# A change to a kernel

A Trainium2 kernel in raw Bass. Each change is traced through the code before it is run; then its result is given, and at the end why.

## The inputs

The reference program's inputs, by name, type and shape:

~~~text
x: float32 [4, 256, 256]
ctx_1024: float32 [4, 4096, 256]
mask_BxS2_bk0: bool [4, 4096]
L0_xattn_g1: float32 [256]
L0_xattn_b1: float32 [256]
L0_xattn_g2: float32 [256]
L0_xattn_b2: float32 [256]
L0_xattn_Wq: float32 [256, 1024]
L0_xattn_Wkv: float32 [256, 2048]
L0_xattn_Wout: float32 [1024, 256]
L0_attn_Wq: float32 [256, 256]
L0_attn_bq: float32 [256]
L0_attn_Wk: float32 [2, 256, 256]
L0_attn_bk: float32 [2, 256]
L0_attn_Wv: float32 [2, 256, 256]
L0_attn_bv: float32 [2, 256]
L0_attn_Wo: float32 [256, 256]
L0_attn_bo: float32 [256]
L0_attn_ln_g: float32 [256]
L0_attn_ln_b: float32 [256]
L0_ffn_Wqkv: float32 [6, 256, 3072]
L0_ffn_q_scale: float32 [6, 64]
L0_ffn_k_scale: float32 [6, 64]
L0_ffn_Wo: float32 [6, 1024, 256]
L0_ffn_ln_g: float32 [6, 256]
L0_ffn_ln_b: float32 [6, 256]
L0_ffn_W1: float32 [6, 256, 1364]
L0_ffn_b1: float32 [6, 1364]
L0_ffn_W2: float32 [6, 682, 256]
L0_ffn_b2: float32 [6, 256]
~~~

## The kernel

This version passes the check below. Parts that the changes do not touch are left out, as marked.

~~~python
import itertools
from contextlib import ExitStack
import concourse.bass as bass
import numpy as np
from concourse import mybir
F32 = mybir.dt.float32
F32R = mybir.dt.float32r
I32 = mybir.dt.int32
U8 = mybir.dt.uint8
ALU = mybir.AluOpType
ACT = mybir.ActivationFunctionType
AX = mybir.AxisListType
P = 128
B, T, D = 4, 256, 256
S = 4096
# ... lines 16 to 19 left out
KD = D // P
CHUNK = 256
# ... lines 22 to 24 left out
LAYERS = 6
FF = int(D * 4 * 2 / 3)
FM = (FF + P - 1) // P
# ... lines 28 to 33 left out
WINDOW = 64
LH, LD = 16, 16
EPS = 1e-5
HIGH, LOW = 0, 1
PARTS = ((HIGH, HIGH), (LOW, HIGH), (HIGH, LOW))
WIDE_PARTS = ((HIGH, HIGH), (HIGH, LOW), (LOW, HIGH))
FAR = 3.0e38
# ... lines 41 to 54 left out
V_FG, V_FB, V_B1A, V_B1G = 0, 2, 4, 4 + FM
KINDS = 4 + 2 * FM
ROWS = R_LAYER + KINDS * LAYERS
def constants():
# ... lines 59 to 72 left out
    scale = base[None, :] ** ((t - T // 2) / np.float32(WINDOW // 2))[:, None]
    scale = np.concatenate([scale, scale], -1).astype(np.float32)
    sign = np.where(np.arange(DH) < DH // 2, -1.0, 1.0).astype(np.float32)
    both = [(np.cos(freqs) * s, np.sin(freqs) * sign * s) for s in (-np.float32(QK_SCALE) * scale, 1.0 / scale)]
# ... lines 77 to 94 left out
LINEAR_COUNTS = ("xn_ready", "xnT_full", "xnT_done", "q_full", "q_done", "kv_full", "kv_done",
                 "state_full", "state_done", "out_full", "yn_ready", "ynT_full", "ynT_done", "x_full", "x_done")
LAYER_COUNTS = ("w_high", "w_low", "xT_high", "vec_done", "tables_done", "xT_full", "xT_done", "qkv_full", "qkv_done", "square_done",
# ... lines 98 to 104 stand in the diff
        self.ctx = ctx
        self.x_moved = self.sem("x_moved")
        self.dve_held, self.held = self.sem("dve_held"), self.sem("held")
        with ExitStack() as shared:
            self.x = self.sb("x_all", [P, B * TT, D], ctx=shared)
        first = self.sb("w1_high0", [P, W1_COLS], F32R)
        self.xnT_high = self.sb("xnT_high", [P, KD, T], F32R)
        self.sb("x_rest", [P, B * TT * D - W1_COLS - KD * T])
        self.w1_high = [first]
# ... lines 114 to 122 left out
        for kk in reversed(range(KD)):
# ... lines 124 to 142 left out
        self.w_high = self.sb("w_high", [P, KD, 3 * INNER], F32R)
        with ExitStack() as shared:
            self.w_raw = self.sb("w_raw", [P, KD, 3 * INNER], F32, shared)
        self.w_low = self.sb("w_low", [P, KD, 3 * INNER], F32R)
# ... lines 147 to 149 left out
        self.w1_low = self.sb("w1_low", [P, KD, W1_COLS], F32R)
# ... lines 151 to 195 left out
def cross_attention(k):
    nc, io = k.nc, k.io
    k.place_linear_weights()
    U = 16
    RING = 4
    ON_ACT = 4
    with ExitStack() as ctx:
        sb = lambda name, shape, dt=F32: k.sb(name, shape, dt, ctx)
        with ExitStack() as shared:
            first = lambda name, shape, dt=F32: k.sb(name, shape, dt, shared)
# ... lines 206 to 226 left out
        bias = sb("bias", [P, CHUNK])
# ... lines 228 to 254 left out
        ps = k.banks("ps_cross", ctx)
# ... lines 256 to 268 left out
        any_out, any_in, words_in, wkv_loaded, w_high, w_split = (
            sem(n) for n in ("any_out", "any_in", "words_in", "wkv_loaded", "w_high", "w_split"))
        ctx_in, chunk_mask_in, bias_done = sem("ctx_in"), sem("chunk_mask_in"), sem("bias_done")
        ln_var, ln_rstd, xn_ready = sem("ln_var"), sem("ln_rstd"), sem("xn_ready")
# ... lines 273 to 297 left out
        def _(sp):
# ... lines 299 to 320 left out
            for kind, src in sources:
                r, at = kind * LAYERS, shifted.get(kind, 0)
                sp.dma_start(layer_rows[r:r + LAYERS, at:at + src.shape[1]], src).then_inc(layer_rows_in, 16)
# ... lines 324 to 582 left out
        def _(act):
# ... lines 584 to 615 left out
            def exps(u, pair):
                for h in (2 * pair, 2 * pair + 1):
                    for t in range(TT):
                        ins = act.activation(prob[:, t, h, :], prob[:, t, h, :], ACT.Exp, bias=new_top[:, t, h:h + 1],
                                             scale=-1.0, accum_out=chunk_sum[:, t, h:h + 1])
                ins.then_inc(p_ready, 2)
            def probs_out(u, pair):
                for t in range(KT):
                    act.wait_ge(pT_full, u + 2 * pair + t + 1)
                    act.activation(probT[:, pair % RING, t, :], ps[:, TURN + t, :], ACT.Copy).then_inc(pT_done, 1)
# ... lines 626 to 705 left out
        def _(dve):
# ... lines 707 to 791 left out
            def minima(u, pair, key_bias, banks=PAIR_SCORE):
                dve.wait_ge(s_full, u + 2 * (pair + 1))
                hold(dve, dve_held)
                for t in range(TT):
                    for i in range(2):
                        h = 2 * pair + i
                        ins = dve.tensor_tensor_reduce(
                            out=prob[:, t, h, :], in0=ps[:, banks[pair % 2] + i, t * CHUNK:(t + 1) * CHUNK], in1=key_bias,
                            scale=1.0, scalar=FAR, op0=ALU.add, op1=ALU.min, accum_out=chunk_top[:, t, h:h + 1])
# ... lines 801 to 817 left out
            def probs_out(u, pair):
                if pair < ON_ACT:
                    dve.wait_ge(pT_full, u + 2 * pair + 2)
                    return
                dve.wait_ge(pT_done, u + 2 * ON_ACT)
                dve.wait_ge(o_full, u + 4 * ((pair - RING) // 2 + 1))
                for t in range(KT):
                    dve.wait_ge(pT_full, u + 2 * pair + t + 1)
                    dve.tensor_copy(probT[:, pair % RING, t, :], ps[:, TURN + t, :]).then_inc(pT_done, 1)
# ... lines 827 to 852 left out
            def normalise(ch, u, turn, part):
# ... lines 854 to 860 left out
                dve.tensor_tensor(to_head, o[:, :, cols].rearrange("p t (h d) -> p t h d", d=DH),
                                  rtotal[:, :, heads].unsqueeze(3).broadcast_to([P, TT, 8, DH]), ALU.mult).then_inc(fin_ready, 1)
            def add_x(turn):
                for t in range(TT):
                    dve.wait_ge(x_full, turn * 2 + t + 1)
                    xt = k.x[:, (turn - 1) * TT + t, :]
                    dve.tensor_tensor(xt, ps[:, OUT + t, 0:D], xt, ALU.add).then_inc(x_done, 1)
            lat_out(chain, 1, SCORE)
            for kk in range(KD):
                dve.wait_ge(w_high, kk + 1)
# ... lines 871 to 918 left out
            def batch(turn):
                bits = attended(dve, turn - 1)
                def step(c):
# ... lines 922 to 924 left out
                    dve.tensor_scalar(bias[:, :], chunk_mask[:, :], -1.0, -FAR, ALU.add, ALU.mult).then_inc(bias_done, U)
# ... lines 926 to 1014 left out
        def _(pool):
# ... lines 1016 to 1021 left out
            def root(ln, n):
                pool.wait_ge(ln_var, ln + 1)
                pool.tensor_tensor(rstd[:, 0:n], var[:, 0:n], half[:, 0:n], ALU.pow).then_inc(ln_rstd, 1)
# ... lines 1025 to 1059 left out
            for kk in range(KD):
                pool.wait_ge(w_high, KD + kk + 1)
# ... lines 1062 to 1107 left out
def linear_parts(k, ps, y_out, sb):
    io = k.io
    U = 16
# ... lines 1111 to 1115 left out
    xnT = sb("lin_xnT", [P, KD, T])
# ... lines 1117 to 1134 left out
    ln_var, ln_rstd, dve_step, half_set = (sem(f"lin_{n}") for n in ("ln_var", "ln_rstd", "dve_step", "half_set"))
# ... lines 1136 to 1147 left out
    def tensor(pe):
        def turn_xn(u, b):
# ... lines 1150 to 1156 left out
            ins.then_inc(xnT_full, U)
        def queries(u):
            pe.wait_ge(xnT_done, u + U)
# ... lines 1160 to 1164 left out
        def keys_values(u, j):
            s, t = divmod(j, TT)
            if j == 0:
                pe.wait_ge(xnT_done, u + U)
# ... lines 1169 to 1210 left out
    def scalar(act):
        def xn_out(u):
            act.wait_ge(xnT_full, u + U)
            act.wait_ge(kv_full, u)
            act.wait_ge(q_full, u)
            act.activation(xnT[:, :, :], ps[:, TURN, :].rearrange("p (k t) -> p k t", k=KD), ACT.Copy).then_inc(xnT_done, U)
        def queries_out(u):
            act.wait_ge(q_full, u + U)
            act.wait_ge(out_full, u)
            for m in range(KD):
                ins = act.activation(qT[:, m, :], ps[:, QUERY, m * T:(m + 1) * T], ACT.Identity,
                                     bias=k.cols[:, R_BQ + m:R_BQ + m + 1], scale=1.0)
            ins.then_inc(q_done, U)
        def yn_out(u):
            act.wait_ge(ynT_full, u + U)
            act.wait_ge(x_full, u)
            for kk in range(KD):
                ins = act.activation(ynT[:, kk, :], ps[:, TURN_Y, kk * T:(kk + 1) * T], ACT.Identity,
                                     bias=k.cols[:, R_LB + kk:R_LB + kk + 1], scale=k.cols[:, R_LG + kk:R_LG + kk + 1])
            ins.then_inc(ynT_done, U)
        return xn_out, queries_out, yn_out
    def vector(dve):
        ch = Chain(dve, dve_step)
        xt = lambda b, t: k.x[:, b * TT + t, :]
        def moments(src, kind):
# ... lines 1236 to 1243 left out
            dve.tensor_scalar(var[:, kind, :], mv[:, kind, :, 1], EPS, None, ALU.add).then_inc(ln_var, 1)
        def normal(src, dst, n, kind):
            dve.wait_ge(ln_rstd, n + 1)
# ... lines 1247 to 1253 left out
        def keys_values_out(u, j):
# ... lines 1255 to 1259 left out
            dve.tensor_tensor(kv[:, s, t, :, :].rearrange("p n c -> p (n c)"), ps[:, KV + j % 2, :],
                              bkv[:, s, :, :].rearrange("p n c -> p (n c)"), ALU.add).then_inc(kv_done, 4)
        def states_out(u):
# ... lines 1263 to 1267 left out
            dve.tensor_tensor(state[:, :, :], ps[:, STATE, KD * P:2 * KD * P].rearrange("p (m e) -> p m e", m=KD),
                              state0[:, :, :], ALU.mult).then_inc(st_done, U)
# ... lines 1270 to 1281 left out
        def add_out(u, b):
            both = k.x[:, b * TT:(b + 1) * TT, :]
            dve.wait_ge(x_full, u + U)
            dve.tensor_tensor(both, ps[:, X, :].rearrange("p (t c) -> p t c", t=TT), both, ALU.add).then_inc(x_done, U)
# ... lines 1286 to 1288 left out
        def first_y(b, n):
            normal(lambda t: xt(b, t), lambda t: k.y[:, b * TT + t, :], n, SUM_Y).then_inc(y_out, U)
        return moments_x, normal_x, keys_values_out, states_out, moments_out, normal_out, add_bias, add_out, moments_y, first_y
    def gpsimd(pool):
# ... lines 1293 to 1296 left out
        def root(n, kind):
            pool.wait_ge(ln_var, n + 1)
            pool.tensor_tensor(rstd[:, kind, :], var[:, kind, :], half[:, :], ALU.pow).then_inc(ln_rstd, 1)
        return begin, root
    return sync, tensor, scalar, vector, gpsimd, (SUM_X, SUM_OUT, SUM_Y)
def local_layers(k):
    nc = k.nc
    k.place_layer_weights()
    U = 16
    LAYER = B * U
    SLOTS = 12
# ... lines 1308 to 1313 stand in the diff
        wqk_in, wv_in, wo_in, w1_in, w2_in, b2_in, scale_in = k.wqk_in, k.wv_in, k.wo_in, k.w1_in, k.w2_in, k.b2_in, k.scale_in
        cos = sb("cos", [P, TT, 2, DH])
        sin = sb("sin", [P, TT, 2, DH])
        vec = sb("vec", [P, KINDS])
# ... lines 1318 to 1331 left out
        late = sb("late", [P, B * TT, P])
# ... lines 1333 to 1336 left out
        ps = k.banks("ps_loc", ctx)
        y_out = k.layer_counts[-1]
# ... lines 1339 to 1345 left out
        with ExitStack() as shared:
            xnT = k.sb("xnT_loc", [P, KD, T], F32, shared)
        xnT_parts = (k.xnT_high, sb("xnT_low", [P, KD, T], F32R))
# ... lines 1349 to 1355 left out
        DENSE, WIDE_OUT, FFN_OUT, TURN, OUT = 0, 2, 3, 6, 7
        TURN_QK = (4, 5, 2, 3)
        XN_TURN, X_TURN, FIRST_X = 4, 5, DENSE + 1
# ... lines 1359 to 1367 left out
        sem = k.sem
        zeros_set = sem("zeros_set")
# ... lines 1370 to 1376 stand in the diff
        late_in = [sem(f"late_in{b}") for b in range(B)]
        x_sum, out_done = sem("x_sum"), sem("out_done")
        late_full, f2_half, x_mid, edge_set = sem("late_full"), sem("f2_half"), sem("x_mid"), sem("edge_set")
# ... lines 1380 to 1388 left out
        def after_piece(h):
            return h + 1 if h < PIECES - 1 else LAYER
        block = ctx.enter_context(nc.Block())
        @block.sync
        def _(sp):
# ... lines 1394 to 1396 left out
            def shift(L, b):
                sp.wait_ge(y_mid, L + U * (b + 1))
                sp.dma_start(late[1:P, b * TT:(b + 1) * TT, :], k.y[0:P - 1, b * TT:(b + 1) * TT, P:D]).then_inc(late_in[b], 16)
                sp.dma_start(late[0:1, b * TT + 1, :], k.y[P - 1:P, b * TT, P:D]).then_inc(late_in[b], 16)
# ... lines 1401 to 1404 left out
            def widening_weights(L, i):
                sp.wait_ge(f_full, L)
                k.load_layer_weights(sp, i, "w1")
            def narrowing_weights(L, i):
                sp.wait_ge(b2_done, L)
                k.load_bias(sp, i)
                sp.wait_ge(f2_full, L)
                k.load_layer_weights(sp, i, "w2")
            def park_x():
                sp.wait_ge(y_out, 2 * LAYER)
                sp.dma_start(out_dram, k.x[:, :, :]).then_inc(k.x_moved, 16)
            def fetch_x():
                sp.wait_ge(k.x_moved, X_PARKED)
                sp.wait_ge(qkv_full, (LAYERS + 1) * LAYER)
# ... lines 1419 to 1457 left out
        def _(pe):
            def turn_x(a, b, now=None):
                pe.wait_ge(y_out, a + U)
# ... lines 1461 to 1471 left out
            def project(a, b, j):
                if j == 0:
                    pe.wait_ge(xT_done, a + U)
                    pe.wait_ge(u_done, a - 2 * U)
                if b == 0 and (j < 4 or j in (8, 9)):
                    pe.wait_ge(w_low, a + after_piece(2 * (j if j < 4 else j - 4) + 1))
# ... lines 1478 to 1486 left out
            def turn_qk(a, first, turned):
# ... lines 1488 to 1490 left out
                for g in range(8):
# ... lines 1492 to 1496 left out
                    if g == 3 and not first:
                        pe.wait_ge(y_out, a - U + LAYER)
# ... lines 1499 to 1548 left out
            def project_out(a, b):
# ... lines 1550 to 1557 left out
                ins.then_inc(y_full, U)
            def turn_xn(f, a):
                pe.wait_ge(xn_done, f + U)
                pe.wait_ge(s_read, a + 2 * RING)
                for kk in range(KD):
                    for t in range(TT):
                        ins = pe.transpose(ps[:, XN_TURN, kk * T + t * P:kk * T + (t + 1) * P],
                                           xn[:, t, kk * P:(kk + 1) * P], k.ident)
                ins.then_inc(xnT_full, U)
            def widen(a, b, m, ahead):
# ... lines 1568 to 1574 stand in the diff
                    pe.wait_ge(qkv_done, a + 2 * U + (SLOTS - 1 if m == 0 else U))
                if m >= 2:
                    pe.wait_ge(u_done, a + m - 1)
                for part in range(2 if m < FM - 1 else 1):
                    col = part * GATE_MAIN + FAT[m]
                    for n, (px, pw) in enumerate(WIDE_PARTS):
                        if m == 0 and px == LOW:
                            pe.wait_ge(xnT_done, a + U)
                        for kk in range(KD):
                            ins = pe.matmul(ps[:, DENSE + m % 2, part * T:(part + 1) * T], w1_parts[pw][kk][:, col:col + P],
                                            xnT_parts[px][:, kk, :], start=n + kk == 0,
                                            stop=n + kk == len(WIDE_PARTS) + KD - 2)
                ins.then_inc(f_full, 1 if m < FM - 1 else U - FM + 1)
            def narrow(a, b, before_last=False):
                if b == 0:
                    pe.wait_ge(w2_in, a + LAYER)
                pe.wait_ge(u_done, a + U)
# ... lines 1592 to 1597 left out
                ins.then_inc(f2_full, U)
# ... lines 1599 to 1608 left out
            def narrow_last(a):
                pe.wait_ge(u_done, a + U)
                for t, bank in enumerate((FFN_OUT, WIDE_OUT)):
                    if t == 0:
                        pe.wait_ge(y_out, a - U + LAYER + U)
# ... lines 1614 to 1617 left out
            def slot(L, b, ffn, ahead, turn):
                a = L + U * b
                f, fb = L + U * (b - 1), (b - 1) % B
# ... lines 1621 to 1751 left out
        def _(act):
            def x_out(a, bank=X_TURN):
# ... lines 1754 to 1756 left out
                act.activation(xT[:, HIGH, 1, 1:T], ps[:, bank, T:2 * T - 1], ACT.Copy).then_inc(xT_high, U)
            def weights_high(L, h):
                if h == 0:
                    act.wait_ge(wqk_in, L + LAYER)
                if h == 8:
                    act.wait_ge(wv_in, L + LAYER)
                kk, cols = piece(h)
                act.activation(wqkv[HIGH][:, kk, cols], w_raw[:, kk, cols], ACT.Copy)\
                    .then_inc(w_high, 1 if h < PIECES - 1 else LAYER - PIECES + 1)
            def qkv_out(a, b, j):
# ... lines 1767 to 1772 left out
                dst = qk[:, t, part * 512:(part + 1) * 512] if j < 8 else v[b % 2][:, t, part * 512:(part + 1) * 512]
                act.activation(dst, ps[:, DENSE + j % 2, :], ACT.Copy).then_inc(qkv_done, 1 if j < SLOTS - 1 else U - SLOTS + 1)
            def squares(a, t):
                act.wait_ge(qkv_done, a + 4 * (t + 1))
                act.wait_ge(norm2_done, a + 8 * t)
                act.activation(square, qk[:, t, :], ACT.Square).then_inc(square_done, 8)
# ... lines 1779 to 1784 left out
            def exps(a, pair):
                act.wait_ge(s_read, a + 2 * (pair + 1))
                for e in range(2):
                    h = 2 * pair + e
                    for t in range(TT):
                        pr = prob[:, 2 * (pair % RING) + e, t, :]
                        ins = act.activation(pr, pr, ACT.Exp, bias=top[:, h, t:t + 1], scale=-1.0,
                                             accum_out=total[:, h, t:t + 1])
                ins.then_inc(exp_done, 2)
            def probs_out(a, pair):
                act.wait_ge(o_full, a + (4 * ((pair - TURNED) // 2 + 1) if pair >= TURNED else 0))
                act.wait_ge(pT_full, a + 2 * pair + 2)
                act.activation(pT[:, pair % TURNED, :, :, :].rearrange("p i t q -> p (i t q)"), ps[:, TURN, :],
                               ACT.Copy).then_inc(pT_done, 2)
            def o_out(a, g):
                if g == 0:
                    act.wait_ge(y_full, a)
# ... lines 1802 to 1820 stand in the diff
                    for part, kk in itertools.product(range(2), range(KD)):
                        act.activation(w1_parts[part][kk][:, FF:GATE_REST], zero.broadcast_to([P, GATE_REST - FF]), ACT.Copy)
                act.wait_ge(w1_in, L + LAYER)
                for h in range(W1_PIECES):
                    kk, cols = w1_piece(h)
                    act.activation(w1_parts[HIGH][kk][:, cols], w1[:, kk, cols], ACT.Copy).then_inc(w1_split_high, w1_step(h))
            def gates(a, m):
                n = FWIDE[m]
                act.wait_ge(u_done, a + max(m - 1, 0))
                act.wait_ge(f_full, a + after(m, FM - 1))
                p0, col = (0, T) if m < FM - 1 else (DH, 0)
                act.activation(gate[0:n, m % 2, :], ps[p0:p0 + n, DENSE + m % 2, col:col + T], ACT.Gelu,
                               bias=vec[p0:p0 + n, V_B1G + m:V_B1G + m + 1]).then_inc(gate_done, 1 if m < FM - 1 else U - FM + 1)
            def slot(L, b, ffn, ahead, turn, split=False, late=False):
                a = L + U * b
                f, fb = L + U * (b - 1), (b - 1) % B
# ... lines 1837 to 1849 left out
                probs_out(a, 0)
# ... lines 1851 to 1853 left out
                probs_out(a, 1)
# ... lines 1855 to 1861 left out
                    qkv_out(n, nb, 7)
                probs_out(a, 2)
# ... lines 1864 to 1872 stand in the diff
                probs_out(a, 3)
                if ffn:
                    xn_high(f, L if b else L - LAYER, fb)
# ... lines 1876 to 1916 stand in the diff
                    weights_high(L + LAYER, 11)
                if b == 0:
                    widening_high(L, not ffn)
            def layer(L, first, last):
                slot(L, 0, not first, True, True)
                slot(L, 1, True, True, True)
                slot(L, 2, True, True, not last, split=not last)
                slot(L, 3, True, not last, not last, late=not last)
            lin_xn_out, lin_queries_out, yn_out = linear_scalar(act)
            act.wait_ge(zeros_set, 1)
            for part in (HIGH, LOW):
# ... lines 1928 to 1931 left out
            weights_high(LAYER, 0)
            weights_high(LAYER, 1)
            lin_queries_out(2 * U)
            weights_high(LAYER, 2)
            weights_high(LAYER, 3)
# ... lines 1937 to 1953 left out
            weights_high(LAYER, 10)
# ... lines 1955 to 1957 left out
            weights_high(LAYER, 11)
            yn_out(2 * U)
            squares(LAYER, 1)
# ... lines 1961 to 1969 left out
            with act.Fori(1, LAYERS - 1) as i:
                layer(act.snap(i * LAYER + LAYER), False, False)
# ... lines 1972 to 1978 stand in the diff
        def _(dve):
            def by_head(t):
                return qk[:, t, :].rearrange("p (s h d) -> p s h d", s=2, d=DH)
            def x_low(a, bank=X_TURN):
                dve.wait_ge(xT_high, a + U)
                dve.tensor_tensor(xT[:, LOW, 0, :], ps[:, bank, 0:T], xT[:, HIGH, 0, :], ALU.subtract)
                dve.tensor_tensor(xT[:, LOW, 1, 1:T], ps[:, bank, T:2 * T - 1], xT[:, HIGH, 1, 1:T], ALU.subtract)\
# ... lines 1986 to 1991 stand in the diff
            def norms(a, t):
                at = a + 8 * t
                dve.wait_ge(square_done, at + 8)
                dve.wait_ge(rnorm_done, at)
                dve.tensor_reduce(norm2[:, :], square.rearrange("p (h d) -> p h d", d=DH), AX.X, ALU.add)\
                    .then_inc(norm2_done, 8)
                dve.wait_ge(norm2_done, at + 8)
                dve.tensor_scalar(norm2_floor[:, :], norm2[:, :], 1e-24, None, ALU.max).then_inc(floor_done, 8)
            def twists(a, L, t, half):
# ... lines 2001 to 2006 left out
                dst, src = (hi, lo) if half else (lo, hi)
                dve.tensor_tensor(to_head[:, :, :, dst], by_head(t)[:, :, :, src],
                                  sin[:, t, :, dst].unsqueeze(2).broadcast_to([P, 2, H, DH // 2]), ALU.mult)\
                    .then_inc(twist_done, 4)
            def cosines_both(a, t):
                dve.wait_ge(twist_done, a + 8 * t + 8)
                dve.tensor_tensor(by_head(t), by_head(t), cos[:, t, :, :].unsqueeze(2).broadcast_to([P, 2, H, DH]), ALU.mult)\
                    .then_inc(cos_done, 8)
# ... lines 2015 to 2019 left out
            def sums(a, t):
                dve.wait_ge(cos_done, a + 8 * t + 8)
                cols = slice(INNER if t == TT - 1 else 0, 2 * INNER)
                dve.tensor_tensor(qk[:, t, cols], qk[:, t, cols], work[:, 1, cols], ALU.add).then_inc(sum_done, 8)
# ... lines 2024 to 2029 left out
            def q_sum(a, t):
                dve.wait_ge(q_cos_done, a + U)
                dve.tensor_tensor(qk[:, t, 0:INNER], qk[:, t, 0:INNER], work[:, 1, 0:INNER], ALU.add).then_inc(q_rope_done, U)
# ... lines 2033 to 2038 left out
            def minima(a, b, pair):
# ... lines 2040 to 2046 left out
                for t in range(TT):
                    band = k.const[:, C_BAND0:C_BAND0 + P] if t == 0 else k.const[:, C_BAND1:C_BAND1 + P]
                    for e in range(2):
                        h = 2 * pair + e
                        bank, cols = score_at(pair, e, t)
                        ins = dve.tensor_tensor_reduce(
                            out=prob[:, 2 * (pair % RING) + e, t, :], in0=ps[:, bank, cols], in1=band,
                            scale=rnorm[:, b % 2, t, h:h + 1], scalar=FAR, op0=ALU.add, op1=ALU.min,
# ... lines 2055 to 2060 left out
            def share(a, pair):
                two = slice(2 * pair, 2 * pair + 2)
                pr = prob[:, ring(pair), :, :].rearrange("p h t k -> p (h t) k")
                by = total[:, two, :].rearrange("p h t -> p (h t)").unsqueeze(2).broadcast_to([P, 2 * TT, P])
# ... lines 2065 to 2072 stand in the diff
            def add_attention(a, b):
                dve.wait_ge(y_full, a + U)
                both = k.y[:, b * TT:(b + 1) * TT, :]
                dve.tensor_tensor(both, ps[:, WIDE_OUT, :].rearrange("p (t c) -> p t c", t=TT), both, ALU.add).then_inc(y_mid, U)
            def halves(b, t, last):
                return (k.y[:, b * TT + t, 0:P], ps[:, TURN, t * P:(t + 1) * P] if last else late[:, b * TT + t, :])
            def moments(a, b, shifts, last=False):
# ... lines 2080 to 2082 left out
                else:
                    dve.wait_ge(late_in[b], shifts)
# ... lines 2085 to 2094 left out
                dve.tensor_scalar(var[:, :], mv[:, :, 1], EPS, None, ALU.add).then_inc(ln_var, U)
            def normal(a, b, last=False):
                dve.wait_ge(xnT_full, a)
                dve.wait_ge(ln_rstd, a + U)
                for t in range(TT):
                    for n, part in enumerate(halves(b, t, last)):
# ... lines 2101 to 2108 stand in the diff
                n = FWIDE[m]
                if m == 0:
                    dve.wait_ge(f2_full, a)
                dve.wait_ge(gate_done, a + after(m, FM - 1))
                dve.scalar_tensor_tensor(out=uT[0:n, m, :], in0=ps[0:n, DENSE + m % 2, 0:T],
                                         scalar=vec[0:n, V_B1A + m:V_B1A + m + 1], in1=gate[0:n, m % 2, :],
                                         op0=ALU.add, op1=ALU.mult).then_inc(u_done, 1 if m < FM - 1 else U - FM + 1)
            def add_ffn(a, b):
                dve.wait_ge(b2_done, a + U)
                dve.wait_ge(f2_full, a + U)
                both = k.y[:, b * TT:(b + 1) * TT, :]
                dve.tensor_tensor(both, ps[:, FFN_OUT, :].rearrange("p (t c) -> p t c", t=TT), both, ALU.add).then_inc(y_out, U)
            def layer_vectors(L, i):
                dve.wait_ge(gate_done, L)
                dve.wait_ge(u_done, L)
                kinds = k.cols[:, R_LAYER:ROWS].rearrange("p (v i) -> p v i", i=LAYERS)
                dve.tensor_copy(vec[:, :], kinds[:, :, bass.ds(i, 1)].rearrange("p v o -> p (v o)")).then_inc(vec_done, LAYER)
# ... lines 2126 to 2142 stand in the diff
                if first:
                    add_out(4 * U, 3)
                    first_y(2, 7)
# ... lines 2146 to 2149 left out
                share(a, 0)
                if ffn:
                    moments(f, fb, shifts)
# ... lines 2153 to 2166 stand in the diff
                if ahead:
# ... lines 2168 to 2173 stand in the diff
                share(a, 4)
                if ahead:
# ... lines 2176 to 2216 stand in the diff
                if ffn:
                    gated(f, 4)
# ... lines 2219 to 2232 stand in the diff
                if ffn:
                    add_ffn(f, fb)
# ... lines 2235 to 2241 stand in the diff
            keys_values_out(U, 1)
            keys_values_out(U, 2)
            add_bias(1)
# ... lines 2245 to 2296 left out
            x_low(LAYER + U, FIRST_X)
            moments_y(3 * U, 2)
            layer(LAYER, 0, 32, 0, True, False)
            for i in range(1, LAYERS - 1):
                layer(i * LAYER + LAYER, i, i * 32 + 32, i * 32, False, False)
# ... lines 2302 to 2307 stand in the diff
            dve.wait_ge(k.x_moved, X_BACK)
            done = k.x_back[:, FINISHED[0], :]
            dve.tensor_tensor(done, done, k.y[:, FINISHED[0], :], ALU.add).then_inc(x_sum, 1)
            for m in range(1, FM):
                gated(f, m)
            dve.wait_ge(x_mid, 1)
            for t, bank in enumerate((FFN_OUT, WIDE_OUT)):
                dve.wait_ge(f2_half, t + 1)
                xt = k.x_back[:, FINISHED[t + 1], :].rearrange("p o d -> p (o d)")
                dve.tensor_tensor(xt, ps[:, bank, 0:D], xt, ALU.add).then_inc(x_sum, 1)
        @block.gpsimd
        def _(pool):
            lin_begin, lin_root = linear_gpsimd(pool)
            lin_begin()
            pool.memset(half[:, :], -0.5)
            for buf in (zero[:, :], late[0:1, :, :]):
# ... lines 2324 to 2331 stand in the diff
            def tables(L, i):
                pool.wait_ge(cos_done, L)
                pool.wait_ge(q_cos_done, L)
                scale = head_scale
                for t in range(TT):
                    row = lambda at: k.const[:, at + t * 2 * DH:at + (t + 1) * 2 * DH].rearrange("p (s d) -> p s d", s=2)
                    pool.tensor_tensor(cos[:, t, :, :], row(C_COS), scale[:, :, :], ALU.mult)
                    lo, hi = slice(0, DH // 2), slice(DH // 2, DH)
                    for dst, src in ((lo, hi), (hi, lo)):
                        ins = pool.tensor_tensor(sin[:, t, :, dst], row(C_SIN)[:, :, dst], scale[:, :, src], ALU.mult)
# ... lines 2342 to 2348 left out
            def squares(a):
                pool.wait_ge(qkv_done, a + 4)
                pool.wait_ge(norm2_done, a)
                pool.tensor_tensor(square, qk[:, 0, :], qk[:, 0, :], ALU.mult).then_inc(square_done, 8)
            def loads(count):
                return count if isinstance(count, int) else pool.snap(count)
            def widening_low(L):
                for h in range(W1_PIECES):
                    kk, cols = w1_piece(h)
                    pool.wait_ge(w1_split_high, L + (h + 1 if h < W1_PIECES - 1 else LAYER))
                    pool.tensor_tensor(w1_parts[LOW][kk][:, cols], w1[:, kk, cols], w1_parts[HIGH][kk][:, cols], ALU.subtract)\
                        .then_inc(w1_split_low, w1_step(h))
            def norm(a, i, b):
                pool.wait_ge(ln_var, a + U)
                pool.tensor_tensor(rstd[:, :], var[:, :], half[:, 0:TT], ALU.pow).then_inc(ln_rstd, U)
                pool.wait_ge(xn_done, a + U)
# ... lines 2365 to 2367 left out
                pool.tensor_tensor(both, both, b2[:, :, :].broadcast_to([P, TT, D]), ALU.add).then_inc(b2_done, U)
            def layer(L, i, last_i, first, last):
                if not first:
                    norm(L - U, last_i, B - 1)
                squares(L + U)
                rotate(L + U, 1)
                widening_low(L)
                for b in range(1, B - 1):
                    norm(L + U * (b - 1), i, b - 1)
# ... lines 2377 to 2408 stand in the diff
            lin_root(7, SUM_Y)
            lin_root(8, SUM_Y)
            layer(LAYER, 0, 0, True, False)
            with pool.Fori(1, LAYERS - 1) as i:
                layer(pool.snap(i * LAYER + LAYER), i, pool.snap(i - 1), False, False)
            layer(LAYERS * LAYER, LAYERS - 1, LAYERS - 2, False, True)
            pool.wait_ge(qkv_done, (LAYERS + 1) * LAYER)
            pool.memset(w_raw[:, 0, 1:P], 0.0)
            pool.tensor_copy(w_raw[:, 0, 0:1], k.const[:, C_ID + P - 1:C_ID + P]).then_inc(edge_set, 1)
            norm(LAYERS * LAYER + U * (B - 1), LAYERS - 1, B - 1)
            pool.wait_ge(b2_done, (LAYERS + 1) * LAYER)
            last = slice((B - 1) * TT, B * TT)
            pool.wait_ge(k.x_moved, X_BACK)
            pool.tensor_tensor(k.x_back[:, last, :], k.x_back[:, last, :], k.y[:, last, :], ALU.add).then_inc(x_mid, 1)
# ... lines 2423 to 2431 left out
def prepare(nc, inputs):
    arrays, io = {}, {}
    def add(name, a):
# ... lines 2435 to 2438 left out
        add(name, inputs[name if name in ("x", "ctx_1024") else f"L0_{name}"])
# ... lines 2440 to 2451 left out
~~~

## The check

Each version is built for the chip and then run in the instruction-level simulator with its race detector on. The run must end, and the outputs must be finite and agree with the reference within bounds. A version can fail by a data race, a semaphore race, a deadlock, NaN or inf, wrong values, a read of memory that it has not written, or a refusal by the build. The simulator fills memory that was never written with NaN and refuses most reads of bytes that still belong to an earlier tile. The race detector takes semaphore waits and drains, with what follows from them, as order. Queue order serves between TensorE's matmuls and transposes, except in the row-tile case below; on another engine it does not order a compute instruction's write after an earlier compute instruction's read, whatever the distance. It also counts as data races, when nothing orders them, two engines on one PSUM bank and 32-partition quadrant, reads included; two matmuls from different row tiles of one tiling mode into one bank and quadrant; and two Pool instructions in which different Q7 cores both read or both write the same 16 partitions, the cores being counted from each operand's start partition. A wait on an engine's compute instruction covers its earlier compute instructions. Most reads of SBUF or PSUM bytes last written under another tensor's name are refused, padding included.

## Change 1, to the kernel above

~~~diff
--- before.py
+++ after.py
@@ -98,7 +98,7 @@
                 "norm2_done", "floor_done", "rnorm_done", "twist_done", "cos_done", "sum_done", "rope_done", "q_cos_done", "q_rope_done", "qk_full",
                 "q_done", "k_done", "s_full", "s_read", "exp_done", "rtotal_done", "p_done", "pT_full", "pT_done", "o_full",
                 "o_done", "y_full", "y_mid", "bn_done", "ln_stats", "ln_var", "ln_rstd", "xn_done", "xnT_full", "xnT_done",
-                "w1_high", "w1_low", "xnT_high", "f_full", "gate_done", "u_done", "f2_full", "b2_done", "y_out")
+                "w1_high", "w1_low", "xnT_high", "xnT_copied", "f_full", "gate_done", "u_done", "f2_full", "b2_done", "y_out")
 class Kernel:
     def __init__(self, nc, ctx, io):
         self.nc, self.io = nc, io
@@ -1308,6 +1308,7 @@
     RING = 6
     TURNED = 3
     PIECES = 12
+    ON_POOL = 8
     with ExitStack() as ctx:
         sb = lambda name, shape, dt=F32: k.sb(name, shape, dt, ctx)
         wqkv, w_raw, wo, w1, w2, b2, head_scale = (k.w_high, k.w_low), k.w_raw, k.wo, k.w1, k.w2, k.b2, k.head_scale
@@ -1370,7 +1371,7 @@
         (w_high, w_low, xT_high, vec_done, tables_done, xT_full, xT_done, qkv_full, qkv_done, square_done, norm2_done, floor_done,
          rnorm_done, twist_done, cos_done, sum_done, rope_done, q_cos_done, q_rope_done, qk_full, q_done, k_done, s_full, s_read,
          exp_done, rtotal_done, p_done, pT_full, pT_done, o_full, o_done, y_full, y_mid, bn_done, ln_stats, ln_var,
-         ln_rstd, xn_done, xnT_full, xnT_done, w1_split_high, w1_split_low, xnT_copied, f_full, gate_done, u_done, f2_full, b2_done,
+         ln_rstd, xn_done, xnT_full, xnT_done, w1_split_high, w1_split_low, xnT_high, xnT_copied, f_full, gate_done, u_done, f2_full, b2_done,
          y_out) = k.layer_counts
         dve_held, pe_held = k.dve_held, k.held
         mid_in = [sem(f"mid_in{n}") for n in range(2)]
@@ -1568,7 +1569,7 @@
                 if m == 0:
                     if b == 0:
                         pe.wait_ge(w1_split_low, a + LAYER)
-                    pe.wait_ge(xnT_copied, a + U // 2)
+                    pe.wait_ge(xnT_high, a + U)
                 if m < 2:
                     pe.wait_ge(u_done, a)
                 if m < 2 and ahead:
@@ -1802,19 +1803,15 @@
                 act.wait_ge(o_full, a + 4 * (g + 1))
                 act.activation(oT[:, 2 * g:2 * g + 2, :], ps[:, OUT, :].rearrange("p (i t) -> p i t", i=2), ACT.Copy)\
                     .then_inc(o_done, 4)
-            def xn_part(dst):
-                for kk in range(KD):
-                    ins = act.activation(dst[:, kk, :], ps[:, XN_TURN, kk * T:(kk + 1) * T], ACT.Identity,
-                                         bias=vec[:, V_FB + kk:V_FB + kk + 1], scale=vec[:, V_FG + kk:V_FG + kk + 1])
-                ins.then_inc(xnT_copied, U // 2)
             def xn_high(a, L, b):
                 if b == 0:
                     act.wait_ge(vec_done, L + LAYER)
                 act.wait_ge(f_full, a)
                 act.wait_ge(xnT_full, a + U)
-                xn_part(xnT_parts[HIGH])
-            def xn_copy():
-                xn_part(xnT)
+                for kk in range(KD):
+                    ins = act.activation(xnT_parts[HIGH][:, kk, :], ps[:, XN_TURN, kk * T:(kk + 1) * T], ACT.Identity,
+                                         bias=vec[:, V_FB + kk:V_FB + kk + 1], scale=vec[:, V_FG + kk:V_FG + kk + 1])
+                ins.then_inc(xnT_high, U)
             def widening_high(L, first):
                 if first:
                     act.wait_ge(k.x_moved, X_PARKED)
@@ -1864,9 +1861,9 @@
                 if ahead:
                     qkv_out(n, nb, 8)
                 exps(a, 6)
+                o_out(a, 0)
                 if ahead:
                     qkv_out(n, nb, 9)
-                o_out(a, 0)
                 exps(a, 7)
                 if ahead:
                     qkv_out(n, nb, 10)
@@ -1876,41 +1873,34 @@
                 if ahead:
                     qkv_out(n, nb, 11)
                 probs_out(a, 4)
-                if ffn:
-                    xn_copy()
                 if turn:
                     x_out(L + U * (b + 2))
                 probs_out(a, 5)
                 if ffn:
                     gates(f, 0)
+                    gates(f, 1)
+                if ahead:
+                    squares(n, 1)
                 probs_out(a, 6)
-                if split:
-                    weights_high(L + LAYER, 0)
-                if ffn:
-                    gates(f, 1)
-                if split:
-                    weights_high(L + LAYER, 1)
-                    weights_high(L + LAYER, 2)
                 if ffn:
                     gates(f, 2)
+                probs_out(a, 7)
+                if ffn:
+                    gates(f, 3)
                 if split:
-                    weights_high(L + LAYER, 3)
+                    for h in range(4):
+                        weights_high(L + LAYER, h)
+                o_out(a, 3)
+                if split:
                     weights_high(L + LAYER, 4)
-                probs_out(a, 7)
-                if split:
                     weights_high(L + LAYER, 5)
                 if ffn:
-                    gates(f, 3)
-                if ahead:
-                    squares(n, 1)
-                o_out(a, 3)
+                    gates(f, 4)
+                    gates(f, 5)
                 if split:
                     weights_high(L + LAYER, 6)
                     weights_high(L + LAYER, 7)
                     weights_high(L + LAYER, 8)
-                if ffn:
-                    gates(f, 4)
-                    gates(f, 5)
                 if split:
                     weights_high(L + LAYER, 9)
                     weights_high(L + LAYER, 10)
@@ -1972,7 +1962,6 @@
             layer(LAYERS * LAYER, False, True)
             f = LAYERS * LAYER + U * (B - 1)
             xn_high(f, LAYERS * LAYER, B - 1)
-            xn_copy()
             for m in range(FM):
                 gates(f, m)
         @block.vector
@@ -1986,6 +1975,8 @@
                     .then_inc(xT_done, U)
             def weights_low(L, h):
                 dve.wait_ge(w_high, L + after_piece(h))
+                if h == ON_POOL:
+                    dve.wait_ge(w_low, L + ON_POOL)
                 kk, cols = piece(h)
                 dve.tensor_tensor(wqkv[LOW][:, kk, cols], w_raw[:, kk, cols], wqkv[HIGH][:, kk, cols], ALU.subtract)\
                     .then_inc(w_low, 1 if h < PIECES - 1 else LAYER - PIECES + 1)
@@ -2065,8 +2056,6 @@
                 dve.wait_ge(rtotal_done, a + 2 * (pair + 1))
                 dve.tensor_tensor(pr, pr, by, ALU.mult).then_inc(p_done, 2)
             def o_out(a, g):
-                if g == 0:
-                    dve.wait_ge(y_full, a)
                 dve.wait_ge(o_full, a + 4 * (g + 1))
                 dve.tensor_copy(oT[:, 2 * g:2 * g + 2, :], ps[:, OUT, :].rearrange("p (i t) -> p i t", i=2))\
                     .then_inc(o_done, 4)
@@ -2101,8 +2090,18 @@
                         ins = dve.tensor_scalar(xn[:, t, n * P:(n + 1) * P], part, mv[:, t, 0:1], rstd[:, t:t + 1],
                                                 ALU.subtract, ALU.mult)
                 ins.then_inc(xn_done, U)
+            def xn_copy(a, L, b):
+                if b == 0:
+                    dve.wait_ge(vec_done, L + LAYER)
+                dve.wait_ge(xnT_done, a)
+                dve.wait_ge(xnT_full, a + U)
+                for kk in range(KD):
+                    ins = dve.tensor_scalar(xnT[:, kk, :], ps[:, XN_TURN, kk * T:(kk + 1) * T], vec[:, V_FG + kk:V_FG + kk + 1],
+                                            vec[:, V_FB + kk:V_FB + kk + 1], ALU.mult, ALU.add)
+                ins.then_inc(xnT_copied, U)
             def xn_low(a):
                 dve.wait_ge(xnT_copied, a + U)
+                dve.wait_ge(xnT_high, a + U)
                 dve.tensor_tensor(xnT_parts[LOW][:, :, :], xnT[:, :, :], xnT_parts[HIGH][:, :, :], ALU.subtract)\
                     .then_inc(xnT_done, U)
             def gated(a, m):
@@ -2126,17 +2125,12 @@
                 dve.wait_ge(vec_done, L + LAYER)
             (moments_x, normal_x, keys_values_out, states_out, moments_out, normal_out, add_bias, add_out, moments_y,
              first_y) = linear_vector(dve)
-            def slot(L, b, i, shifts, ffn, ahead, turn, split=False, late=False, first=False):
+            def slot(L, b, i, shifts, ffn, ahead, turn, late=False, first=False):
                 a = L + U * b
                 f, fb = L + U * (b - 1), (b - 1) % B
                 n = L + U * (b + 1)
                 nL = L if b < B - 1 else L + LAYER
-                if late:
-                    weights_low(L + LAYER, 7)
                 k_out(a)
-                if late:
-                    weights_low(L + LAYER, 8)
-                    weights_low(L + LAYER, 9)
                 minima(a, b, 0)
                 if b == 1:
                     layer_vectors(L, i)
@@ -2153,14 +2147,14 @@
                 if first:
                     first_y(3, 8)
                 inverse(a, 1)
-                if late:
-                    weights_low(L + LAYER, 10)
-                    weights_low(L + LAYER, 11)
                 share(a, 1)
                 if ffn:
                     normal(f, fb)
                 inverse(a, 2)
                 minima(a, b, 3)
+                if late:
+                    weights_low(L + LAYER, 8)
+                    weights_low(L + LAYER, 9)
                 minima(a, b, 4)
                 minima(a, b, 5)
                 share(a, 2)
@@ -2168,6 +2162,9 @@
                     twists(n, nL, 0, 0)
                 inverse(a, 3)
                 share(a, 3)
+                if late:
+                    weights_low(L + LAYER, 10)
+                    weights_low(L + LAYER, 11)
                 minima(a, b, 6)
                 minima(a, b, 7)
                 inverse(a, 4)
@@ -2176,41 +2173,39 @@
                     norms(n, 0)
                 inverse(a, 5)
                 share(a, 5)
+                if ffn:
+                    xn_copy(f, L if b else L - LAYER, fb)
                 if ahead:
                     twists(n, nL, 0, 1)
+                if ffn:
+                    xn_low(f)
+                if ahead:
                     cosines_both(n, 0)
+                o_out(a, 1)
                 inverse(a, 6)
                 share(a, 6)
                 if ffn:
-                    xn_low(f)
-                o_out(a, 1)
-                if turn:
-                    x_low(L + U * (b + 2))
+                    gated(f, 0)
                 inverse(a, 7)
                 share(a, 7)
                 if ffn:
-                    gated(f, 0)
-                if split:
-                    weights_low(L + LAYER, 0)
+                    gated(f, 1)
+                o_out(a, 2)
                 if ahead:
                     sums(n, 0)
-                o_out(a, 2)
                 if ffn:
-                    gated(f, 1)
-                if split:
-                    weights_low(L + LAYER, 1)
+                    gated(f, 2)
+                if ahead:
+                    norms(n, 1)
+                if turn:
+                    x_low(L + U * (b + 2))
+                if ffn:
+                    gated(f, 3)
                 if ahead:
                     twists(n, nL, 1, 0)
                     scaled_keys(n, (b + 1) % B, 0)
-                if ffn:
-                    gated(f, 2)
-                if split:
-                    weights_low(L + LAYER, 2)
-                if ffn:
-                    gated(f, 3)
                 if ahead:
                     twists(n, nL, 1, 1)
-                    norms(n, 1)
                     cosines(n, 1, 1)
                     sums(n, 1)
                     cosines(n, 1, 0)
@@ -2219,14 +2214,8 @@
                     gated(f, 5)
                 if ahead:
                     q_sum(n, 1)
-                if split:
-                    weights_low(L + LAYER, 3)
-                    weights_low(L + LAYER, 4)
-                    weights_low(L + LAYER, 5)
                 if ahead:
                     scaled_keys(n, (b + 1) % B, 1)
-                if split:
-                    weights_low(L + LAYER, 6)
                 add_attention(a, b)
                 if not ahead:
                     moments(a, b, None, last=True)
@@ -2235,7 +2224,7 @@
             def layer(L, i, shifts, last_shifts, first, last):
                 slot(L, 0, i, last_shifts, not first, True, True, first=first)
                 slot(L, 1, i, shifts, True, True, True)
-                slot(L, 2, i, shifts, True, True, not last, split=not last)
+                slot(L, 2, i, shifts, True, True, not last)
                 slot(L, 3, i, shifts, True, not last, not last, late=not last)
             moments_x(3)
             keys_values_out(U, 0)
@@ -2302,6 +2291,7 @@
             layer(LAYERS * LAYER, LAYERS - 1, LAYERS * 32, LAYERS * 32 - 32, False, True)
             f = LAYERS * LAYER + U * (B - 1)
             normal(f, B - 1, last=True)
+            xn_copy(f, LAYERS * LAYER, B - 1)
             xn_low(f)
             gated(f, 0)
             dve.wait_ge(y_out, (LAYERS + 2) * LAYER - U)
@@ -2324,8 +2314,8 @@
                 ins = pool.memset(buf, 0.0)
             ins.then_inc(zeros_set, 1)
             pool.wait_ge(zeros_set, 1)
-            def weights_low(h):
-                pool.wait_ge(w_high, LAYER + after_piece(h))
+            def weights_low(L, h):
+                pool.wait_ge(w_high, L + after_piece(h))
                 kk, cols = piece(h)
                 pool.tensor_tensor(wqkv[LOW][:, kk, cols], w_raw[:, kk, cols], wqkv[HIGH][:, kk, cols], ALU.subtract)\
                     .then_inc(w_low, 1 if h < PIECES - 1 else LAYER - PIECES + 1)
@@ -2377,32 +2367,36 @@
                     squares(L + U * (b + 1))
                     rotate(L + U * (b + 1), b + 1)
                 if not last:
+                    weights_low(L + LAYER, 0)
+                    weights_low(L + LAYER, 1)
                     pool.wait_ge(scale_in, loads(i * 32 + 64))
                     tables(L + LAYER, i + 1)
+                    for h in range(2, ON_POOL):
+                        weights_low(L + LAYER, h)
                 norm(L + U * (B - 2), i, B - 2)
                 if not last:
                     squares(L + LAYER)
                     rotate(L + LAYER, 0)
             lin_root(0, SUM_X)
-            weights_low(0)
+            weights_low(LAYER, 0)
             lin_root(1, SUM_OUT)
-            weights_low(1)
-            weights_low(2)
-            weights_low(3)
-            weights_low(4)
+            weights_low(LAYER, 1)
+            weights_low(LAYER, 2)
+            weights_low(LAYER, 3)
+            weights_low(LAYER, 4)
             pool.wait_ge(scale_in, 32)
             tables(LAYER, 0)
-            weights_low(5)
+            weights_low(LAYER, 5)
             lin_root(2, SUM_Y)
-            weights_low(6)
+            weights_low(LAYER, 6)
             lin_root(3, SUM_OUT)
-            weights_low(7)
-            weights_low(8)
-            weights_low(9)
-            weights_low(10)
+            weights_low(LAYER, 7)
+            weights_low(LAYER, 8)
+            weights_low(LAYER, 9)
+            weights_low(LAYER, 10)
             rotate(LAYER, 0, (0,))
             lin_root(4, SUM_OUT)
-            weights_low(11)
+            weights_low(LAYER, 11)
             rotate(LAYER, 0, (1,))
             lin_root(5, SUM_Y)
             lin_root(6, SUM_OUT)
~~~

### Trace

1. The hunks, in order.
 - Counts list: adds the name `"xnT_copied"` after `"xnT_high"`.
 - Locals: `ON_POOL = 8`; the tuple unpacking gains `xnT_high` before `xnT_copied`.
 - PE `widen`: waits `xnT_high >= a + U` in place of `xnT_copied >= a + U // 2`.
 - Act: `xn_part` and `xn_copy` go; `xn_high` writes `xnT_parts[HIGH]` from bank `XN_TURN` and adds U to `xnT_high`.
 - Act slot: `o_out(a, 0)` moves before `qkv_out(n, nb, 9)`; `gates`, `squares` and `weights_high` are reordered; the tail loses `xn_copy()`.
 - DVE `weights_low`: a `w_low` wait at h = 8; `o_out` loses its `y_full` wait.
 - DVE: a new `xn_copy` reads `XN_TURN` and writes `xnT`; `xn_low` waits on two counts.
 - DVE slot: reordered; split pieces 0 to 7 leave; 8 to 11 stay in the late slot. The tail gains `xn_copy`.
 - Pool: `weights_low(L, h)`, and pieces 0 to 7 of the next layer's weights around `tables`.

2. Names and counts. The old list had `"w1_high", "w1_low", "xnT_high", "f_full"` against locals `w1_split_high, w1_split_low, xnT_copied, f_full`. One name is added on each side in the same position, so the unpacking stays aligned and `k.layer_counts[-1]` is still `y_out`. Each new count rises by U once per batch, which agrees with waits of `a + U`.

3. w_low. Could Pool and DVE increments be mixed? For the next layer Pool adds 1 for h = 0 to 7, bringing the count to L+LAYER+8. DVE at h = 8 waits `w_low >= L + LAYER + 8`, then adds 1, 1, 1 for h = 8, 9 and 10 and `LAYER - 11` at h = 11. The final value is L+2·LAYER, the base for the next layer. In the prologue Pool does all twelve, giving LAYER to 2·LAYER. A PE wait for piece 7 or below can be met only by Pool, so the handover is ordered.

4. Pool against Act over the weights. Pool sits on `w_high >= L + LAYER + h + 1` before `norm(L + U*(B-2))`. Act supplies pieces 0 to 11 in slot 2, and that norm feeds `normal(f)` in slot 3. No printed wait in Act's slot-2 pieces requires that later norm, so no cycle shows here.

5. `xnT` bytes. `xnT` is placed in a `shared` stack that closes before `xnT_low` is placed, which indicates that `xnT_low` reuses its bytes. May `xn_copy` overwrite them while PE still reads the previous LOW part? `xn_copy` waits `xnT_full >= a + U`, set by `turn_xn` for this batch. That also covers earlier PE instructions, if the previous widening stands before it on PE; PE's slot lines are left out. The write under `xnT` comes before `xn_low` reads `xnT`, and `xn_low` then waits `xnT_copied >= a + U`, its own engine's completion. Name and data are in order.

6. Operands of the new instruction: PSUM input, SBUF output, two `[P,1]` fp32 scalars from `vec`. VectorE reads PSUM, and two pointer scalars of one dtype are allowed. `scale*x + bias` becomes multiply then add, a rounding-sized change. The result still gives `copy - high`, so no large value error follows.

7. Bank `XN_TURN` = 4. Before, Act made both reads on one queue. Now Act reads `ps[:, XN_TURN, kk*T:(kk+1)*T]` in `xn_high` and DVE reads the same columns in `xn_copy`, both on all 128 partitions. The Trainium skill's PSUM page says that two engines on one bank and quadrant collide, reads against reads included. Are the two ordered?

8. `xn_high` waits `f_full >= a`, `xnT_full >= a + U` and, for b = 0, `vec_done`. `xn_copy` waits `vec_done`, `xnT_done >= a` and `xnT_full >= a + U`. Neither names the other's count: `xnT_copied` is waited on only by `xn_low`, and `xnT_high` by `xn_low` and PE's `widen`. Each read is released by the same transposes.

9. Could order follow indirectly from DVE's place in the slot? With L = 64 and the slot b = 1, a = 80 and f = 64. Act's order is `exps(80, 6)`, `o_out`, `qkv_out 9`, `exps(80, 7)`, `qkv_out 10`, `probs_out(80, 3)`, `xn_high(64)`. DVE reaches `xn_copy(64)` after `share(80, 5)`. That needs `rtotal_done >= 92`, from the exponentials of pairs 0 to 5, all before `exps(80, 6)` on Act. `minima(80, 7)` needs scores, and Act's `exps(80, 7)` in turn waits `s_read >= 96` from it, so that score cannot depend on `xn_high`. `norms(n, 0)` needs Pool's `squares`, which waits `qkv_done >= n + 4`, early in the slot. Nothing printed makes DVE wait for `xn_high`.

10. The opposite direction: does `xn_high` follow `xn_copy`? `probs_out(80, 3)` needs `pT_full >= 88`, from pair 3's probabilities, which DVE finishes in `share(80, 3)`, before pair 5. The order stays open both ways.

11. The tail is plainer. DVE runs `normal(f)`, then `xn_copy(f, ...)`; Act runs `xn_high(f, ...)`. Once PE finishes `turn_xn(f)`, both waits on `xnT_full` are met together, and their remaining waits concern older events. Both then read bank 4 at once. The neighbouring `x_low` takes the same kind of bank only after `dve.wait_ge(xT_high, a + U)`; `xn_copy` has no counterpart.

12. The remaining moves. `gates(f, 1)` before `probs_out(a, 6)` needs only `f_full` and `u_done >= f`; `gates(f, 2)` needs `gated(f, 0)`, which DVE issues after `share(a, 6)`, and that does not need `probs_out(a, 6)`. `squares(n, 1)` needs `norms(n, 0)`, issued earlier on DVE. The removed `y_full` wait in DVE's `o_out` guarded only g = 0, while the printed slot calls are g = 1 and 2. Whether Act's earlier `o_out(a, 0)` and `gates(f, 1)` fit PE's order rests on lines left out.

13. Forecast: the unordered reads of bank 4 by Act and DVE arise from the first feed-forward slot, and the detector counts them however the schedule falls. A deadlock from the reordering is only a possibility in unseen PE lines. A data race, as a PSUM bank conflict, is expected first.

Verdict before the run: it fails with a data race (chance of passing: 4 in 100).

### Result

The version failed with a data race.

~~~text
PsumBankConflict: PSUM bank conflict (core 0): Activation READ(ps_loc) and the earlier DVE READ(ps_loc) both use PSUM bank 4, partitions 0-31, and nothing orders them: the earlier instruction is DVE instruction #2052 and engine Activation is only synchronized with DVE instructions through #2044.
Prior Instruction I-16578 : DVE TensorScalarPtr out=[dt.float32@xnT_loc_set+256:[[512, 128], [1, 256]]] in=[dt.float32@ps_loc_set+2304:[[4096, 128], [1, 256]], dt.float32@vec_set+1:[[16, 128], [1, 1]], dt.float32@vec_set+3:[[16, 128], [1, 1]]] op0=AluOpType.mult reverse0=False op1=AluOpType.add reverse1=False apply_transpose=False is_tensor_scalar_addr=False is_scalar_tensor_tensor=False is_tensor_tensor_scan=False negate_second_output=False  update:S[loc_xnT_copied]+=16
Current Instruction I-14505 : ACT Activation wait:S[loc_xnT_full]>=80 out=[dt.float32r@xnT_high_set:[[512, 128], [1, 256]]] in=[dt.float32@ps_loc_set+2048:[[4096, 128], [1, 256]], dt.float32@vec_set+2:[[16, 128], [1, 1]], dt.float32@vec_set:[[16, 128], [1, 1]], 0] func=ActivationFunctionType.Identity 
~~~

## Trying a fix

Steps 7 to 9 found this: the DVE read at ps_loc_set+2304 is `xn_copy`'s second column block, Activation's at +2048 is `xn_high`'s first, waiting only `xnT_full>=80`. A repair must put `xn_copy` after `xnT_high`; the reverse wait would also delay PE's `widen`.

~~~diff
--- before.py
+++ after.py
@@ -2092,4 +2092,5 @@
                 ins.then_inc(xn_done, U)
             def xn_copy(a, L, b):
+                dve.wait_ge(xnT_high, a + U)
                 if b == 0:
                     dve.wait_ge(vec_done, L + LAYER)
~~~

Act raises `xnT_high` after both of its bank 4 reads, so the wait orders them before `xn_copy` in slots and tail. It also carries `f_full >= a`, which protects the bytes under `xnT`. Act needs no printed DVE event later than `share(a, 3)` and `minima(a, 7)` to reach `xn_high`, so no cycle is visible. The remaining risk is the reordering against PE lines left out: a deadlock, or bank 4 reused early. Chance of passing: 73 in 100.

The patched version passed the check.

The run confirms that `xnT_high >= a + U` orders the two reads of bank 4 and that PE's left-out order brings no deadlock; the patched version was not run on a chip. The patch cures the fault in the slots and, through the same function, in the tail. It takes away the overlap of the two reads, which was the fault, and it also holds DVE's later instructions, such as `twists(n, nL, 0, 1)`, behind `xnT_high`; before the patch that wait stood after them, in `xn_low`. The "must" before the run is too strict: a wait in `xn_high` for `xnT_copied` would order the same two reads as well, but that version was not run. The same wait left in `xn_low` is now redundant but harmless.

## Why change 1 failed

The deciding rule is in the check and on the Trainium skill's PSUM page: two engines must not meet in one bank and quadrant, reads included, and different columns do not help. Before the change both reads ran on Act, so there was no second engine in this pair. The next `xn_high` waits `f_full`, behind a widening that waited for `xnT_done`, so the reverse order is closed too. A chip is harmed if the reads overlap: the page measures ScalarE against VectorE reads raising the error and mostly returning wrong data.

The trace in hindsight. Steps 7 to 10 decided it and hold: bank 4, two engines, and no count joining them in either direction. The message, with DVE first and Act not waiting for it, is step 10's direction; step 9's a = 80, f = 64 gives the message's wait of 80. Step 1 is loose on one point: of the pieces 0 to 7 that leave DVE, only 0 to 6 stood under `split`, while piece 7 stood under `late`; nothing later rests on it. Step 11's tail pair is a second place for the same fault. The message does not reach it, and the wait inside `xn_copy` covers it. Step 5 leaned on left-out PE lines for the old LOW part; the added wait also carries `xn_high`'s `f_full >= a`. Step 12 leaned on left-out lines for Act's new order. The patched version keeps that order and ends, so no deadlock follows from it there; step 4's cycle over the weights is likewise settled for that version.

To carry over. When one of two accesses to a PSUM bank and quadrant, reads included, moves to another engine, check that a wait or a drain orders the two, directly or through other engines; a shared wait on the producer does not order them.
